# A change to a kernel

A Trainium2 kernel in Tile. Each change is traced through the code before it is run; then its result is given, and at the end why.

## The kernel

This version passes the check below.

~~~python
from contextlib import ExitStack
import numpy as np
import concourse.bass as bass
import concourse.tile as tile
from concourse import mybir
from concourse._compat import with_exitstack
F32 = mybir.dt.float32
BF16 = mybir.dt.bfloat16
AF = mybir.ActivationFunctionType
ALU = mybir.AluOpType
AX = mybir.AxisListType
PSUM = bass.MemoryType.PSUM
DRAM = bass.MemoryType.DRAM
P = 128
C = 8
H = W = 256
HB = 16
RB = H // HB
HP, WP = H + 2, W + 2
NPX = RB * W
NCH = NPX // 512
PW = 8
TY, TX = H // RB, W // PW
SY = TY + 1
SN = (TX + 2) * SY + 1
AT = SY + 1
RN = TX * SY - 1
RINGS = (
    (0, 16, PW - 1, PW, -SY, 1, 0),
    (16, 16, 0, PW, SY, 1, 0),
    (32, 8, (RB - 1) * PW, 1, -1 - SY, 3, SY),
    (56, 8, 0, 1, 1 - SY, 3, SY),
)
RING = 80
CP = 6
HALF = CP // 2
RQ = 4
BLOCK = 7.4
STEPS = 15
R_, EPS_, BETA_ = 3.9, 0.3, 0.15
FLOOR = -1.0e12
ROUND = 12582912.0
MAX_Q = 127.0
def window(ap, offset, dims):
    return bass.AP(ap.tensor, ap.offset + offset, [list(d) for d in dims])
@with_exitstack
def kernel_body(
    ctx, tc, x, patch, ring, taps, pick, wp, bp, wu, bu, wg1, wga, wgb, bg1, wg2, bg2, w1, b1, w2, b2, w3,
    w3h, eye, gavg, gavr, gsel, out,
):
    nc = tc.nc
    B = x.shape[0]
    keep = ctx.enter_context(tc.tile_pool(name="keep", bufs=1))
    dram = ctx.enter_context(tc.tile_pool(name="dram", bufs=1, space=DRAM))
    small = ctx.enter_context(tc.tile_pool(name="small", bufs=4))
    def const(pool, src, shape, name):
        t = pool.tile(shape, F32, name=name)
        nc.sync.dma_start(t, src)
        return t
    gavg_sb = const(keep, gavg, [P, P], "gavg_sb")
    gavr_sb = const(keep, gavr, [P, P], "gavr_sb")
    gsel_sb = const(keep, gsel, [P, 4], "gsel_sb")
    eye_sb = const(keep, eye, [P, P], "eye_sb")
    ones = keep.tile([P, P], F32, name="ones")
    nc.vector.memset(ones, 1.0)
    stat1 = keep.tile([P, B, 2], F32, name="stat1")
    peak1 = keep.tile([P, B], F32, name="peak1")
    x1_d = [dram.tile([P, NPX], F32, name=f"x1_d{b}") for b in range(B)]
    x3_d = [dram.tile([P, NPX], F32, name=f"x3_d{b}") for b in range(2)]
    def stats_parts(pool, bn, dst, avg, tag):
        mv = small.tile([P, 2], F32, name="mv")
        t = small.tile([P, 4], F32, name="t")
        u = small.tile([P, 4], F32, name="u")
        nc.vector.bn_aggr(mv, bn.rearrange("p a b -> p (a b)"))
        yield
        ps = pool.tile([P, 512], F32, name="ps", tag=tag)
        nc.tensor.matmul(ps[:, 0:1], avg, mv[:, 0:1], start=True, stop=True)
        nc.vector.tensor_copy(dst[:, 0:1], ps[:, 0:1])
        nc.vector.tensor_tensor(t[:, 0:1], mv[:, 0:1], dst[:, 0:1], ALU.subtract)
        nc.vector.tensor_tensor(t[:, 1:2], t[:, 0:1], t[:, 0:1], ALU.mult)
        nc.vector.tensor_tensor(t[:, 1:2], t[:, 1:2], mv[:, 1:2], ALU.add)
        yield
        ps2 = pool.tile([P, 512], F32, name="ps2", tag=tag)
        nc.tensor.matmul(ps2[:, 0:1], avg, t[:, 1:2], start=True, stop=True)
        nc.vector.tensor_scalar(u[:, 0:1], ps2[:, 0:1], 1e-5, None, ALU.add)
        yield
        nc.scalar.activation(u[:, 1:2], u[:, 0:1], AF.Sqrt)
        yield
        nc.vector.reciprocal(u[:, 2:3], u[:, 1:2])
        nc.vector.tensor_tensor(u[:, 2:3], u[:, 2:3], u[:, 0:1], ALU.mult)
        nc.vector.tensor_tensor(u[:, 3:4], u[:, 2:3], u[:, 1:2], ALU.add)
        nc.vector.tensor_scalar(u[:, 3:4], u[:, 3:4], 0.5, None, ALU.mult)
        nc.vector.reciprocal(dst[:, 1:2], u[:, 3:4])
    def group_stats(psum, bn, dst, avg):
        for _ in stats_parts(psum, bn, dst, avg, "ps"):
            pass
    def by_group(psum, st):
        sel = small.tile([P, 4, 2], F32, name="sel")
        for j in range(2):
            nc.vector.tensor_scalar(sel[:, :, j], gsel_sb, st[:, j : j + 1], None, ALU.mult)
        ps = psum.tile([P, 512], F32, name="ps")
        nc.tensor.matmul(ps[:, 0:8], ones, sel.rearrange("p a b -> p (a b)"), start=True, stop=True)
        got = small.tile([P, 4, 2], F32, name="got")
        nc.vector.tensor_copy(got.rearrange("p a b -> p (a b)"), ps[:, 0:8])
        return got
    def beside(queue, t, src, q):
        row, long = HB * WP, (HB - 1) * WP - 2
        for i, (p, to, at) in enumerate(((P - C, 1, 0), (0, 0, 1))):
            queue.dma_start(
                t[q + 24 * i : q + 24 * i + 24, :, :].rearrange("p k w -> p (k w)")[
                    :, to * WP : to * WP + long
                ],
                window(src, p * row + at * WP, [[row, C], [1, 3], [1, long]]),
            )
    def top(psum, t, name):
        m = small.tile([P, 1], F32, name=f"m_{name}")
        nc.vector.tensor_reduce(m, t, AX.X, ALU.max, apply_absolute_value=True)
        ps = psum.tile([P, 512], F32, name="ps")
        nc.tensor.matmul(ps[0:1, 0:P], m, eye_sb, start=True, stop=True)
        g = small.tile([1, 1], F32, name=f"g_{name}")
        nc.vector.tensor_reduce(g, ps[0:1, 0:P], AX.X, ALU.max)
        ps2 = psum.tile([P, 512], F32, name="ps2", tag="ps")
        nc.tensor.matmul(ps2[:, 0:1], ones[0:1, :], g, start=True, stop=True)
        got = keep.tile([P, 1], F32, name=f"top_{name}")
        nc.vector.tensor_copy(got, ps2[:, 0:1])
        return got
    with ExitStack() as es:
        wt = es.enter_context(tc.tile_pool(name="wt0", bufs=1))
        imp = es.enter_context(tc.tile_pool(name="im", bufs=2))
        qp = es.enter_context(tc.tile_pool(name="quarters", bufs=2))
        hp = es.enter_context(tc.tile_pool(name="h", bufs=3))
        ps_c = es.enter_context(tc.tile_pool(name="ps_c", bufs=3, space=PSUM))
        ps_n = es.enter_context(tc.tile_pool(name="ps_n", bufs=2, space=PSUM))
        psum = es.enter_context(tc.tile_pool(name="ps_a", bufs=3, space=PSUM))
        patch_sb = const(wt, patch, [P, CP, P], "patch_sb")
        ring_sb = const(wt, ring, [RING, CP, P], "ring_sb")
        taps_sb = const(wt, taps, [P, 9], "taps_sb")
        pick_sb = const(wt, pick, [P, P], "pick_sb")
        wp_sb = const(wt, wp, [72, P], "wp_sb")
        bp_sb = const(wt, bp, [P, 1], "bp_sb")
        wu_sb = const(wt, wu, [P, 4, 32], "wu_sb")
        bu_sb = const(wt, bu, [P, 1], "bu_sb")
        wg1_sb = const(wt, wg1, [P, 3, 3, P], "wg1_sb")
        wga_sb = const(wt, wga, [96, P], "wga_sb")
        wgb_sb = const(wt, wgb, [72, P], "wgb_sb")
        bg1_sb = const(wt, bg1, [P, 1], "bg1_sb")
        wg2_sb = const(wt, wg2, [P, P], "wg2_sb")
        bg2_sb = const(wt, bg2, [P, 1], "bg2_sb")
        for t in (patch_sb, ring_sb):
            flat = t.rearrange("p c m -> p (c m)")
            nc.vector.tensor_scalar(flat, flat, -R_ * (1.0 - BETA_) * EPS_, None, ALU.mult)
        nc.vector.tensor_scalar(taps_sb, taps_sb, -R_ * (1.0 - BETA_) * EPS_, None, ALU.mult)
        nc.vector.tensor_scalar(
            taps_sb[:, 4:5], taps_sb[:, 4:5], -R_ * (1.0 - BETA_) * (1.0 - EPS_), None, ALU.add
        )
        for c in range(CP):
            nc.vector.scalar_tensor_tensor(
                patch_sb[:, c, :], eye_sb, -R_ * (1.0 - BETA_) * (1.0 - EPS_), patch_sb[:, c, :],
                ALU.mult, ALU.add,
            )
        xbs = [wt.tile([P, RB, WP], F32, name=f"xb{i}") for i in range(2)]
        d2s = [wt.tile([P, RQ, W], F32, name=f"d2_{i}") for i in range(2)]
        nh = wt.tile([P, 8, WP], F32, name="nh")
        zero = wt.tile([C, WP], F32, name="zero")
        hbs = [wt.tile([72, 2, WP], F32, name=f"hb{i}") for i in range(2)]
        states = [wt.tile([P, HALF, SN], F32, name=f"state{i}") for i in range(2)]
        rings = [wt.tile([RING, HALF, SN], F32, name=f"rings{i}") for i in range(2)]
        flat = wt.tile([P, NPX], F32, name="flat")
        acc = wt.tile([P, RQ, W], F32, name="acc")
        sts = [[wt.tile([P, 2], F32, name=f"st{j}_{i}") for j in range(2)] for i in range(2)]
        strip = wt.tile([P, RQ + 2, WP], F32, name="strip")
        for t in (*xbs, nh, zero, *hbs, *states, *rings, strip):
            nc.gpsimd.memset(t, 0.0)
        xn_d = [dram.tile([C, HP, WP], F32, name=f"xn_d{i}") for i in range(3)]
        nr_d = [dram.tile([P, HB, WP], F32, name=f"nr_d{i}") for i in range(3)]
        cr_d = [dram.tile([P, HB, WP], F32, name=f"cr_d{i}") for i in range(3)]
        for t in xn_d:
            nc.sync.dma_start(
                window(t, 0, [[HP * WP, C], [(HP - 1) * WP, 2], [1, WP]]),
                nh[0:C, 0:2, :],
            )
        def inner(c):
            return states[c // HALF][:, c % HALF, AT : AT + TX * SY].rearrange("p (x y) -> p x y", y=SY)[:, :, 0:TY]
        def spread(half):
            long = (HALF - 1) * SN + RN
            state = states[half]
            row = state.ap[0][0]
            to = rings[half].rearrange("p c n -> p (c n)")
            for q, n, p, step, far, m, by in RINGS:
                at = p * row + AT + far
                dims = [[step * row, n]] + ([[by, m]] if m > 1 else []) + [[1, long]]
                nc.sync.dma_start(to[q : q + n * m, 0:long], window(state, at, dims))
        def edges():
            nc.sync.dma_start(strip[2:P, 0, 1 : 1 + W], strip[0 : P - 2, RQ, 1 : 1 + W])
            nc.sync.dma_start(strip[0 : P - 2, RQ + 1, 1 : 1 + W], strip[2:P, 1, 1 : 1 + W])
        def errands(b):
            four = [slice(r, r + 4) for r in range(0, RB, 4)]
            if b >= 0:
                xb = xbs[b % 2]
                for r in four:
                    nc.gpsimd.dma_start(
                        window(
                            xn_d[b % 3], (1 + r.start) * WP,
                            [[HP * WP, C], [RB * WP, HB], [1, 4 * WP]],
                        ),
                        xb[:, r, :].rearrange("p r w -> p (r w)"),
                    )
                    yield
            if b + 1 < B:
                xb, d2 = xbs[(b + 1) % 2], d2s[(b + 1) % 2]
                rows = x[b + 1].rearrange("c (k r) w -> (c k) r w", k=HB)
                for r in four:
                    nc.gpsimd.dma_start(xb[:, r, 1 : 1 + W], rows[:, r, :])
                    yield
                nc.gpsimd.dma_start(
                    d2.rearrange("p r w -> p (r w)"),
                    window(
                        x, ((b + 1) * C + CP) * H * W, [[RQ * W, H // RQ], [H * W, 2], [1, RQ * W]]
                    ),
                )
                yield
            if b >= 0:
                for r in four:
                    nc.gpsimd.dma_start(
                        window(
                            nr_d[b % 3], r.start // 4 * C * HB * WP,
                            [[WP, P], [4 * C * HB * WP, 4], [1, WP]],
                        ),
                        xbs[b % 2][:, r, :],
                    )
                    yield
            if b + 1 == B:
                return
            bn = small.tile([P, RB, 6], F32, name="bn0")
            for r in range(0, RB, 2):
                nc.vector.bn_stats(bn[:, r, :], xb[:, r, 1 : 1 + W])
                nc.vector.bn_stats(bn[:, r + 1, :], xb[:, r + 1, 1 : 1 + W])
                yield
            st, st2 = sts[(b + 1) % 2]
            for _ in stats_parts(ps_c, bn, st, gavg_sb, "psc"):
                yield
            yield
            ps = ps_c.tile([P, 512], F32, name="ps", tag="psc")
            nc.tensor.matmul(ps[:, 0:2], pick_sb, st, start=True, stop=True)
            nc.vector.tensor_copy(st2, ps[:, 0:2])
        def lattice(b, ahead):
            xb, d2 = xbs[b % 2], d2s[b % 2]
            st, st2 = sts[b % 2]
            xi = xb[:, :, 1 : 1 + W]
            own = strip[:, 1 : 1 + RQ, 1 : 1 + W]
            def tap(dy, dx):
                nc.vector.scalar_tensor_tensor(
                    acc, strip[:, dy : dy + RQ, dx : dx + W],
                    taps_sb[:, 3 * dy + dx : 3 * dy + dx + 1],
                    d2 if dy == 1 and dx == 0 else acc, ALU.mult, ALU.add,
                )
            nc.vector.tensor_scalar(
                flat.rearrange("p (x r w) -> p r x w", x=TX, r=RB),
                xi.rearrange("p r (x w) -> p r x w", w=PW),
                st[:, 0:1], st[:, 1:2], ALU.subtract, ALU.mult,
            )
            yield 5
            for t4 in range(TX // 4):
                ps = psum.tile([P, 512], F32, name="ps")
                for j in range(4):
                    nc.tensor.transpose(
                        ps[:, bass.ts(j, P)], flat[:, bass.ts(4 * t4 + j, P)], eye_sb
                    )
                nc.scalar.copy(flat[:, bass.ts(t4, 512)], ps)
                if t4 == 0:
                    nc.vector.tensor_scalar(
                        xi, xi, st[:, 0:1], st[:, 1:2], ALU.subtract, ALU.mult
                    )
                if t4 == 1:
                    nc.vector.tensor_scalar(
                        d2, d2, st2[:, 0:1], st2[:, 1:2], ALU.subtract, ALU.mult
                    )
                    nc.vector.scalar_tensor_tensor(own, d2, 1.0, d2, ALU.subtract, ALU.mult)
                    edges()
                yield 1
            dr = flat.rearrange("p (x c y) -> p c x y", x=TX, c=C)
            for c in range(CP):
                nc.vector.scalar_tensor_tensor(
                    inner(c), dr[:, c], 1.0, dr[:, c], ALU.subtract, ALU.mult
                )
                nc.scalar.mul(dr[:, c], dr[:, c], BETA_)
                if c == 0:
                    nc.scalar.mul(d2, d2, BETA_)
                if c % HALF == HALF - 1:
                    spread(c // HALF)
                yield 1.5
            yield 4
            for step in range(STEPS):
                for half in range(2):
                    mine = range(HALF * half, HALF * half + HALF)
                    pss = []
                    for c in mine:
                        ps = ps_c.tile([P, 512], F32, name="psc")
                        pss.append(ps.rearrange("p (x y) -> p x y", y=TY))
                        nc.tensor.matmul(pss[-1], patch_sb[:, c, :], inner(c), start=True, stop=False)
                    for c in mine:
                        nc.tensor.matmul(
                            pss[c % HALF], ring_sb[:, c, :],
                            rings[half][:, c % HALF, 0 : TX * SY].rearrange(
                                "p (x y) -> p x y", y=SY
                            )[:, :, 0:TY],
                            start=False, stop=True,
                        )
                    for c in mine:
                        nc.vector.scalar_tensor_tensor(
                            inner(c), pss[c % HALF], FLOOR, dr[:, c], ALU.max, ALU.add
                        )
                    for c in mine:
                        v = inner(c)
                        if step < STEPS - 1:
                            nc.vector.scalar_tensor_tensor(v, v, 1.0, v, ALU.subtract, ALU.mult)
                        else:
                            nc.vector.tensor_scalar(
                                dr[:, c], v, 0.0001, 1.0 - 0.0001, ALU.max, ALU.min
                            )
                    if step < STEPS - 1:
                        spread(half)
                    for dy in (1,) if half == 0 else (0, 2):
                        for dx in range(3):
                            tap(dy, dx)
                    if half == 1 and step < STEPS - 1:
                        nc.vector.tensor_scalar(acc, acc, FLOOR, None, ALU.max)
                        nc.vector.scalar_tensor_tensor(own, acc, 1.0, acc, ALU.subtract, ALU.mult)
                        edges()
                    if half == 1 and step == STEPS - 1:
                        nc.vector.tensor_scalar(own, acc, 0.0001, 1.0 - 0.0001, ALU.max, ALU.min)
                    next(ahead, None)
                    yield BLOCK
            for t4 in range(TX // 4):
                ps = psum.tile([P, 512], F32, name="ps")
                for j in range(4):
                    nc.tensor.transpose(
                        ps[:, bass.ts(j, P)], flat[:, bass.ts(4 * t4 + j, P)], eye_sb
                    )
                nc.vector.tensor_copy(
                    xb[0 : HB * CP, :, 1 + 32 * t4 : 33 + 32 * t4].rearrange(
                        "p r (x w) -> p r x w", w=PW
                    ),
                    ps[0 : HB * CP].rearrange("p (x r w) -> p r x w", x=4, r=RB),
                )
                yield 1
            for r in range(0, RB, 4):
                nc.gpsimd.dma_start(
                    window(
                        cr_d[b % 3], r // 4 * C * HB * WP,
                        [[WP, HB * CP], [4 * C * HB * WP, 4], [1, WP]],
                    ),
                    xb[0 : HB * CP, r : r + 4, :],
                )
            row = HB * WP
            for q in range(HB // RQ):
                for c in range(2):
                    at = (C * q + CP + c) * row
                    nc.sync.dma_start(
                        window(cr_d[b % 3], at, [[WP, HB], [4 * C * row, RQ], [1, WP]]),
                        window(
                            strip, (2 * q + c) * (RQ + 2) * WP + WP,
                            [[8 * (RQ + 2) * WP, HB], [WP, RQ], [1, WP]],
                        ),
                    )
        def beside_blocks(t, src, q, k0, n, slots):
            row = src.shape[1] * WP
            for i, (p, k) in enumerate(((P - C, k0 - 1), (0, k0 + 1))):
                to = t[q + 24 * i : q + 24 * i + 24, :, :].rearrange("p k w -> p (k w)")
                runs = []
                for j in range(n):
                    at = slots[k + j] if 0 <= k + j < HB else None
                    if runs and at is not None and runs[-1][2] is not None and at == runs[-1][2] + runs[-1][1]:
                        runs[-1][1] += 1
                    else:
                        runs.append([j, 1, at])
                for j, m, at in runs:
                    long = m * WP - 2
                    source, row_, start = (zero, WP, 0) if at is None else (src, row, p * row + at * WP)
                    nc.gpsimd.dma_start(
                        to[:, j * WP : j * WP + long],
                        window(source, start, [[row_, C], [1, 3], [1, long]]),
                    )
        place = [0]
        def gated():
            run = 8 * WP - 2
            SLOTS = [k % 8 for k in range(HB)]
            due = {}
            ims, sums = [], {}
            def load(n, half):
                b, r2 = divmod(n, NCH)
                im = imp.tile([72, 2, 8 * WP], F32, name="im")
                ims.append(im)
                for dy in range(3):
                    for k in range(2):
                        at = ((2 * r2 + k) * RB + 8 * half + dy) * WP
                        nc.gpsimd.dma_start(
                            im[24 * dy : 24 * dy + 24, k, 0:run],
                            window(xn_d[b % 3], at, [[HP * WP, C], [1, 3], [1, run]]),
                        )
                        yield
            def gate(n, quarter):
                b, r2 = divmod(n, NCH)
                k0 = 2 * r2
                if r2 % 2 == 0:
                    for name, t in (("xq", nr_d), ("cq", cr_d)):
                        quarter[name] = qp.tile([P, 4, WP], F32, name=name)
                        nc.gpsimd.dma_start(quarter[name], t[b % 3][:, k0 : k0 + 4, :])
                    quarter["ha"] = qp.tile([96, 4, WP], F32, name="ha")
                    for q, t in ((0, nr_d), (48, cr_d)):
                        beside_blocks(quarter["ha"], t[b % 3], q, k0, 4, range(HB))
                xc = hp.tile([P, 2, W], F32, name="xc", bufs=2)
                for k in range(2):
                    for j in range(4):
                        at = b * C * H * W + ((k0 + k) * RB + j) * W
                        nc.gpsimd.dma_start(
                            xc[32 * j : 32 * j + 32, k, :],
                            window(x, at, [[4 * W, 4], [H * W, C], [1, W]]),
                        )
                yield 0
                xq, cq, ha = (
                    quarter[i][:, 2 * (r2 % 2) : 2 * (r2 % 2) + 2, :] for i in ("xq", "cq", "ha")
                )
                pg = ps_n.tile([P, 512], F32, name="pg", tag="pn")
                o = pg.rearrange("p (k w) -> p k w", w=W)
                for s, src in enumerate((xq, cq, nh[:, k0 % 8 : k0 % 8 + 2, :])):
                    for dx in range(3):
                        nc.tensor.matmul(
                            o, wg1_sb[:, s, dx, :], src[:, :, dx : dx + W],
                            start=s == dx == 0, stop=False,
                        )
                    yield 2.6
                nc.tensor.matmul(o, wga_sb, ha[:, :, 0:W], start=False, stop=False)
                nc.tensor.matmul(o, wgb_sb, hbs[r2 % 2][:, :, 0:W], start=False, stop=True)
                g1 = hp.tile([P, 512], F32, name="g1", tag="gt", bufs=2)
                nc.scalar.activation(g1, pg, AF.Relu, bias=bg1_sb)
                yield 1.7
                pq = psum.tile([P, 512], F32, name="pq", tag="ps")
                nc.tensor.matmul(pq, wg2_sb, g1, start=True, stop=True)
                gt = hp.tile([P, 2, W], F32, name="gt", tag="gt", bufs=2)
                nc.scalar.activation(gt.rearrange("p r w -> p (r w)"), pq, AF.Sigmoid, bias=bg2_sb)
                yield 0.9
                if r2 == 0:
                    sums[b] = (
                        small.tile([P, NCH, 6], F32, name="bn"),
                        small.tile([P, 2, NCH], F32, name="ext"),
                    )
                bn, ext = sums[b]
                ci = cq[:, :, 1 : 1 + W]
                ni = nh[:, k0 % 8 : k0 % 8 + 2, 1 : 1 + W]
                df = hp.tile([P, 2, W], F32, name="df", bufs=1)
                nc.vector.tensor_tensor(df, ci, ni, ALU.subtract)
                nc.vector.tensor_tensor(gt, gt, df, ALU.mult)
                nc.vector.tensor_tensor(gt, gt, ni, ALU.add)
                nc.vector.tensor_tensor(xc, xc, gt, ALU.add)
                flat = xc.rearrange("p k w -> p (k w)")
                nc.vector.bn_stats(bn[:, r2, :], flat)
                nc.vector.tensor_reduce(ext[:, 0, r2 : r2 + 1], flat, AX.X, ALU.max)
                nc.vector.tensor_reduce(ext[:, 1, r2 : r2 + 1], flat, AX.X, ALU.min)
                nc.gpsimd.dma_start(x1_d[b][:, bass.ts(r2, 512)], flat)
                yield 0
                if r2 < NCH - 1:
                    return
                st = stat1[:, b, :]
                for _ in stats_parts(ps_c, bn, st, gavr_sb, "psc"):
                    yield 0
                ext2 = small.tile([P, 2], F32, name="ext2")
                nc.vector.tensor_reduce(ext2[:, 0:1], ext[:, 0, :], AX.X, ALU.max)
                nc.vector.tensor_reduce(ext2[:, 1:2], ext[:, 1, :], AX.X, ALU.min)
                nc.vector.tensor_scalar(ext2, ext2, st[:, 0:1], st[:, 1:2], ALU.subtract, ALU.mult)
                nc.vector.tensor_reduce(
                    peak1[:, b : b + 1], ext2, AX.X, ALU.max, apply_absolute_value=True
                )
                yield 0
            def close(n, pn):
                r2 = n % NCH
                nc.scalar.activation(
                    nh[:, 2 * r2 % 8 : 2 * r2 % 8 + 2, 1 : 1 + W],
                    pn.rearrange("p (k w) -> p k w", w=W), AF.Sigmoid, bias=bu_sb,
                )
                if r2 > 0:
                    beside_blocks(hbs[(r2 - 1) % 2], nh, 0, 2 * r2 - 2, 2, SLOTS)
                if r2 == NCH - 1:
                    beside_blocks(hbs[r2 % 2], nh, 0, 2 * r2, 2, SLOTS)
            def pieces(batch):
                for g in due.pop(batch, ()):
                    w = next(g, None)
                    if w is not None:
                        due.setdefault(batch + 1, []).append(g)
                        yield w
            late = []
            def second():
                n, pn, four = late.pop()
                for hh, r in four:
                    i, q = divmod(r, 4)
                    nc.tensor.matmul(
                        pn[32 * q : 32 * q + 32, :], wu_sb[:, i, :], hh,
                        start=i == 0, stop=i == 3,
                    )
                if four[-1][1] == RB - 1:
                    close(n, pn)
            batch, quarter = 0, None
            for half in range(2):
                for _ in load(0, half):
                    pass
            coming = iter(())
            for n in range(B * NCH):
                place[0] = n
                if n % 2 == 0:
                    quarter = {}
                due.setdefault(batch + 6, []).append(gate(n, quarter))
                for half in range(2):
                    im = ims.pop(0)
                    for rows in ((0, 1, 2, 3), (4, 5, 6, 7)):
                        four = []
                        for i, j in enumerate(rows):
                            ph = psum.tile([P, 512], F32, name="ph", tag="ps")
                            nc.tensor.matmul(
                                ph.rearrange("p (k w) -> p k w", w=W), wp_sb,
                                im[:, :, j * WP : j * WP + W], start=True, stop=True,
                            )
                            hh = hp.tile([P, 512], F32, name="hh", bufs=6)
                            nc.scalar.activation(hh, ph, AF.Relu, bias=bp_sb)
                            four.append((hh, 8 * half + j))
                            next(coming, None)
                            if i % 2 == 0:
                                next(coming, None)
                            if i == 1 and late:
                                second()
                                yield 1.9
                            yield 0.87
                        if half == 0 and rows[0] == 0:
                            pn = ps_n.tile([P, 512], F32, name="pn")
                        late.append((n, pn, four))
                        yield from pieces(batch)
                        batch += 1
                    coming = load(n + 1, half) if n + 1 < B * NCH else iter(())
            second()
            yield 1.9
            while due:
                yield from pieces(batch)
                batch += 1
        with tc.manual_schedule():
            rest, left = gated(), 0.0
            for _ in errands(-1):
                pass
            for b in range(B):
                ahead = errands(b)
                for gap in lattice(b, ahead):
                    if b > 0:
                        left += gap
                        while left > 0 and place[0] < b * NCH:
                            left -= next(rest)
                        left = min(left, 0.0)
                for _ in ahead:
                    pass
            for _ in rest:
                pass
    with ExitStack() as es:
        wt = es.enter_context(tc.tile_pool(name="wt1", bufs=1))
        two = es.enter_context(tc.tile_pool(name="two", bufs=2))
        psum = es.enter_context(tc.tile_pool(name="ps_b", bufs=3, space=PSUM))
        ps_v = es.enter_context(tc.tile_pool(name="ps_v", bufs=5, space=PSUM))
        w1_sb = const(wt, w1, [P, 4, P], "w1_sb")
        b1_sb = const(wt, b1, [P, 1], "b1_sb")
        w2_sb = const(wt, w2, [P, 4, P], "w2_sb")
        b2_sb = const(wt, b2, [P, 1], "b2_sb")
        w3_sb = const(wt, w3, [P, 5, P], "w3_sb")
        w3h_sb = const(wt, w3h, [72, 2, P], "w3h_sb")
        w1f = w1_sb.rearrange("p a b -> p (a b)")
        sc = wt.tile([P, 4], F32, name="sc")
        for j, m in ((0, top(psum, peak1, "x")), (1, top(psum, w1f, "w"))):
            nc.vector.reciprocal(sc[:, j : j + 1], m)
            nc.vector.tensor_scalar(sc[:, j : j + 1], sc[:, j : j + 1], MAX_Q, None, ALU.mult)
        nc.vector.tensor_tensor(sc[:, 2:3], sc[:, 0:1], sc[:, 1:2], ALU.mult)
        nc.vector.reciprocal(sc[:, 3:4], sc[:, 2:3])
        def quantize(dst, t, s):
            nc.vector.tensor_scalar(t, t, s, MAX_Q, ALU.mult, ALU.min)
            nc.vector.tensor_scalar(t, t, -MAX_Q, ROUND, ALU.max, ALU.add)
            nc.scalar.activation(dst, t, AF.Copy, bias=-ROUND)
        w1_bf = wt.tile([P, 4, P], BF16, name="w1_bf")
        quantize(w1_bf.rearrange("p a b -> p (a b)"), w1f, sc[:, 1:2])
        qh = wt.tile([P, HB, WP], BF16, name="qh")
        qb = wt.tile([72, HB, WP], BF16, name="qb")
        xh = wt.tile([P, HB, WP], F32, name="xh")
        xb2 = wt.tile([72, HB, WP], F32, name="xb2")
        xr = wt.tile([P, 2, C, W + 4], F32, name="xr")
        xr2 = wt.tile([72, C, W + 4], F32, name="xr2")
        for t in (qh, qb, xh, xb2, xr, xr2):
            nc.gpsimd.memset(t, 0.0)
        def conv3(src, near, w, i):
            ps = ps_v.tile([P, 512], F32, name="psv")
            o = ps.rearrange("p (k w) -> p k w", w=W)
            for dx in range(3):
                nc.tensor.matmul(
                    o, w[:, dx, :], src[:, 2 * i : 2 * i + 2, dx : dx + W],
                    start=dx == 0, stop=False,
                )
            nc.tensor.matmul(
                o, w[0:72, 3, :], near[:, 2 * i : 2 * i + 2, 0:W], start=False, stop=True
            )
            return ps
        def layer1(b):
            x1 = two.tile([P, NPX], F32, name="x1")
            nc.gpsimd.dma_start(x1, x1_d[b])
            for k in range(4):
                t = two.tile([P, 1024], F32, name="tq")
                nc.vector.tensor_scalar(
                    t, x1[:, bass.ts(k, 1024)], stat1[:, b, 0:1], stat1[:, b, 1:2],
                    ALU.subtract, ALU.mult,
                )
                quantize(
                    qh[:, 4 * k : 4 * k + 4, 1 : 1 + W],
                    t.rearrange("p (r w) -> p r w", w=W), sc[:, 0:1],
                )
            beside(nc.sync, qb, qh, 0)
            x2 = two.tile([P, NPX], F32, name="x2")
            bn = small.tile([P, NCH, 6], F32, name="bn")
            for i in range(NCH):
                ps = conv3(qh, qb, w1_bf, i)
                c = x2[:, bass.ts(i, 512)]
                nc.scalar.activation(c, ps, AF.Identity, bias=b1_sb, scale=sc[:, 3:4])
                nc.vector.tensor_tensor(c, c, x1[:, bass.ts(i, 512)], ALU.add)
                nc.vector.bn_stats(bn[:, i, :], c)
            st = small.tile([P, 2], F32, name="st2")
            group_stats(psum, bn, st, gavr_sb)
            return x2, st
        def layer2(b, x2, st):
            nc.vector.tensor_scalar(
                xh[:, :, 1 : 1 + W], x2.rearrange("p (k w) -> p k w", w=W),
                st[:, 0:1], st[:, 1:2], ALU.subtract, ALU.mult,
            )
            beside(nc.sync, xb2, xh, 0)
            bn = small.tile([P, NCH, 6], F32, name="bn")
            for i in range(NCH):
                ps = conv3(xh, xb2, w2_sb, i)
                c = x2[:, bass.ts(i, 512)]
                nc.vector.scalar_tensor_tensor(c, ps, b2_sb, c, ALU.add, ALU.add)
                nc.vector.bn_stats(bn[:, i, :], c)
            x3 = x3_d[b % 2]
            nc.gpsimd.dma_start(x3, x2)
            st3 = small.tile([P, 2], F32, name="st3")
            group_stats(psum, bn, st3, gavr_sb)
            gs = by_group(psum, st3)
            y = two.tile([P, 2, C, W], F32, name="y")
            for k in range(HB):
                for i in range(4):
                    m = RB * (k % 8) + 4 * i
                    nc.gpsimd.dma_start(
                        y[m : m + 4, k // 8, :, :],
                        window(x3, i * C * NPX + k * W, [[4 * C * NPX, 4], [NPX, C], [1, W]]),
                    )
            return y, gs
        def layer3(b, y, gs):
            for g in range(4):
                for k in range(2):
                    nc.vector.tensor_scalar(
                        xr[:, k, 2 * g : 2 * g + 2, 2 : 2 + W], y[:, k, 2 * g : 2 * g + 2, :],
                        gs[:, g, 0:1], gs[:, g, 1:2], ALU.subtract, ALU.mult,
                    )
            wide = C * (W + 4)
            for k, p, other in ((0, 0, 1), (1, P - 2, 0)):
                nc.sync.dma_start(
                    xr2[10 * k : 10 * k + 10].rearrange("p c w -> p (c w)")[:, 0 : wide - 4],
                    window(xr, (2 * p + other) * wide, [[2 * wide, 2], [1, 5], [1, wide - 4]]),
                )
            for g in range(4):
                for k in range(2):
                    ps = ps_v.tile([P, 512], F32, name="psv")
                    o = ps.rearrange("p (c w) -> p c w", w=W)
                    for dx in range(5):
                        nc.tensor.matmul(
                            o, w3_sb[:, dx, :], xr[:, k, 2 * g : 2 * g + 2, dx : dx + W],
                            start=dx == 0, stop=False,
                        )
                    nc.tensor.matmul(
                        o, w3h_sb[:, k, :], xr2[:, 2 * g : 2 * g + 2, 0:W],
                        start=False, stop=True,
                    )
                    c = y[:, k, 2 * g : 2 * g + 2, :]
                    nc.vector.tensor_tensor(c, o, c, ALU.add)
            for k in range(2):
                nc.sync.dma_start(
                    out[b, :, k * P : (k + 1) * P, :].rearrange("c p w -> p c w"), y[:, k, :, :]
                )
        twos, threes = {}, {}
        for b in range(B + 3):
            if b >= 3:
                layer3(b - 3, *threes.pop(b - 3))
            if 1 <= b <= B:
                threes[b - 1] = layer2(b - 1, *twos.pop(b - 1))
            if b < B:
                twos[b] = layer1(b)
def laid_out(inputs):
    f = np.float32
    K = inputs["L0_conv_K_local"]
    rows = np.arange(P)
    w3 = np.zeros((P, 5, P), f)
    w3h = np.zeros((72, 2, P), f)
    k5 = inputs["L3_conv_weight"][0, 0]
    patch = np.zeros((P, CP, P), f)
    ring = np.zeros((RING, CP, P), f)
    for m in rows:
        for dy in range(3):
            for dx in range(3):
                y, x = m // PW + dy - 1, m % PW + dx - 1
                far = (-SY if x < 0 else SY if x >= PW else 0) + (-1 if y < 0 else y >= RB)
                p = y % RB * PW + x % PW
                if far == 0:
                    patch[p, :, m] = K[:CP, 0, dy, dx]
                for q, n, p0, step, far0, count, by in RINGS:
                    for j in range(count):
                        i, off = divmod(p - p0, step)
                        if far0 + j * by == far and off == 0 and 0 <= i < n:
                            ring[q + i * count + j, :, m] = K[:CP, 0, dy, dx]
    for dy in range(5):
        for m in rows:
            k = m + dy - 2
            if k < 0:
                w3h[10 + 5 * (k + 2) : 15 + 5 * (k + 2), 1, m] = k5[dy]
            elif k >= P:
                w3h[5 * (k - P) : 5 * (k - P) + 5, 0, m] = k5[dy]
            else:
                w3[k, :, m] = k5[dy]
    def on_rows(w):
        o, i = w.shape[:2]
        a = np.zeros((RB, i, 3, RB, o), f)
        for r in range(RB):
            for dy in range(3):
                if 0 <= r + dy - 1 < RB:
                    a[r + dy - 1, :, :, r, :] = w[:, :, dy, :].transpose(1, 2, 0)
        turn = np.arange(RB) % 4 * 4 + np.arange(RB) // 4
        return a[turn][:, :, :, turn].reshape(RB * i, 3, RB * o)
    def beside(w):
        o, i = w.shape[:2]
        a = np.zeros((2, i, 3, RB, o), f)
        a[0, :, :, 0, :] = w[:, :, 0, :].transpose(1, 2, 0)
        a[1, :, :, RB - 1, :] = w[:, :, 2, :].transpose(1, 2, 0)
        return a.reshape(6 * i, RB * o)
    def whole(w):
        a = np.zeros((P, 4, P), f)
        a[:, 0:3] = on_rows(w)
        a[0 : 6 * w.shape[1], 3] = beside(w)
        return a
    def per_row(v):
        return np.tile(v, RB)[:, None]
    Wg1 = inputs["L0_conv_Wg1"]
    parts = [Wg1[:, C * s : C * s + C] for s in range(3)]
    wgb = np.zeros((72, P), f)
    wgb[0:48] = beside(parts[2])
    wu = np.zeros((P, 4, 4, C), f)
    for r in range(4):
        wu[:, r, r] = inputs["L0_conv_Wu"][:, :, 0, 0].T
    wg2 = np.zeros((RB, C, RB, C), f)
    for r in range(RB):
        wg2[r, :, r, :] = inputs["L0_conv_Wg2"][:, :, 0, 0].T
    pair = np.arange(P) % C // 2
    gavr = (pair[:, None] == pair).astype(f) / f(32)
    gavg = np.zeros((P, P), f)
    gsel = np.zeros((P, 4), f)
    for g in range(4):
        gavg[32 * g : 32 * g + 32, 32 * g : 32 * g + 32] = 1 / 32
        gsel[2 * g, g] = 1
    arrays = dict(
        x=inputs["x"],
        patch=patch,
        ring=ring,
        taps=np.tile(K[CP:, 0].reshape(2, 9), (P // 2, 1)),
        pick=np.repeat((np.arange(P) == HB * CP)[:, None], P, 1).astype(f),
        wp=inputs["L0_conv_Wp"].transpose(2, 1, 3, 0).reshape(72, P),
        bp=inputs["L0_conv_bp"][:, None],
        wu=wu.reshape(P, 4, 4 * C),
        bu=per_row(inputs["L0_conv_bu"]),
        wg1=np.stack([on_rows(w) for w in parts], 1),
        wga=np.concatenate([beside(w) for w in parts[:2]]),
        wgb=wgb,
        bg1=per_row(inputs["L0_conv_bg1"]),
        wg2=wg2.reshape(P, P),
        bg2=per_row(inputs["L0_conv_bg2"]),
        w1=whole(inputs["L1_conv_weight"]),
        b1=per_row(inputs["L1_conv_bias"]),
        w2=whole(inputs["L2_conv_weight"]),
        b2=per_row(inputs["L2_conv_bias"]),
        w3=w3,
        w3h=w3h,
        eye=np.eye(P, dtype=f),
        gavg=gavg,
        gavr=gavr,
        gsel=gsel,
    )
    return {k: np.ascontiguousarray(v) for k, v in arrays.items()}
def program(arrays):
    import concourse.bacc as bacc
    nc = bacc.Bacc("TRN2", target_bir_lowering=False, num_devices=1)
    args = {
        name: nc.dram_tensor(f"in_{name}", a.shape, F32, kind="ExternalInput").ap()
        for name, a in arrays.items()
    }
    out = nc.dram_tensor("out", arrays["x"].shape, F32, kind="ExternalOutput").ap()
    with tile.TileContext(nc) as tc:
        kernel_body(tc, **args, out=out)
    return nc
def kernel(**inputs):
    from concourse.bass_utils import run_bass_kernel_spmd
    arrays = laid_out({k: np.asarray(v) for k, v in inputs.items()})
    nc = program(arrays)
    r = run_bass_kernel_spmd(nc, [{f"in_{k}": a for k, a in arrays.items()}], core_ids=[0])
    return r.results[0]["out"]
~~~

## The check

Each version is built for the chip and then run in the instruction-level simulator with its race detector on. The run must end, and the outputs must be finite and agree with the reference within bounds. A version can fail by a data race, a semaphore race, a deadlock, NaN or inf, wrong values, a read of memory that it has not written, or a refusal by the build. The simulator fills memory that was never written with NaN and refuses most reads of bytes that still belong to an earlier tile. Tile gives a tile its slot at its first write; tiles of one tag take their slots in the order in which the code first writes them, while other ready work may be reordered; a deadlock over slots is found when the kernel is built.

## Change 1, to the kernel above

~~~diff
--- before.py
+++ after.py
@@ -35,7 +35,7 @@
 CP = 6
 HALF = CP // 2
 RQ = 4
-BLOCK = 7.4
+BLOCK = 6.5
 STEPS = 15
 R_, EPS_, BETA_ = 3.9, 0.3, 0.15
 FLOOR = -1.0e12
@@ -45,7 +45,7 @@
     return bass.AP(ap.tensor, ap.offset + offset, [list(d) for d in dims])
 @with_exitstack
 def kernel_body(
-    ctx, tc, x, patch, ring, taps, pick, wp, bp, wu, bu, wg1, wga, wgb, bg1, wg2, bg2, w1, b1, w2, b2, w3,
+    ctx, tc, x, patch, ring, taps, kern, pick, wp, bp, wu, bu, wg1, wga, wgb, bg1, wg2, bg2, w1, b1, w2, b2, w3,
     w3h, eye, gavg, gavr, gsel, out,
 ):
     nc = tc.nc
@@ -66,7 +66,7 @@
     stat1 = keep.tile([P, B, 2], F32, name="stat1")
     peak1 = keep.tile([P, B], F32, name="peak1")
     x1_d = [dram.tile([P, NPX], F32, name=f"x1_d{b}") for b in range(B)]
-    x3_d = [dram.tile([P, NPX], F32, name=f"x3_d{b}") for b in range(2)]
+    x3_d = [dram.tile([C, H, W], F32, name=f"x3_d{b}") for b in range(2)]
     def stats_parts(pool, bn, dst, avg, tag):
         mv = small.tile([P, 2], F32, name="mv")
         t = small.tile([P, 4], F32, name="t")
@@ -135,6 +135,7 @@
         patch_sb = const(wt, patch, [P, CP, P], "patch_sb")
         ring_sb = const(wt, ring, [RING, CP, P], "ring_sb")
         taps_sb = const(wt, taps, [P, 9], "taps_sb")
+        kern_sb = const(wt, kern, [P, CP, 9], "kern_sb")
         pick_sb = const(wt, pick, [P, P], "pick_sb")
         wp_sb = const(wt, wp, [72, P], "wp_sb")
         bp_sb = const(wt, bp, [P, 1], "bp_sb")
@@ -153,6 +154,14 @@
         nc.vector.tensor_scalar(
             taps_sb[:, 4:5], taps_sb[:, 4:5], -R_ * (1.0 - BETA_) * (1.0 - EPS_), None, ALU.add
         )
+        lift = wt.tile([P, CP], F32, name="lift")
+        nc.vector.tensor_reduce(lift, kern_sb, AX.X, ALU.add)
+        nc.vector.tensor_scalar(
+            lift, lift, 0.25 * R_ * (1.0 - BETA_) * EPS_, 0.25 * R_ * (1.0 - BETA_) * (1.0 - EPS_),
+            ALU.mult, ALU.add,
+        )
+        minus = wt.tile([P, 1], F32, name="minus")
+        nc.vector.memset(minus, -0.5)
         for c in range(CP):
             nc.vector.scalar_tensor_tensor(
                 patch_sb[:, c, :], eye_sb, -R_ * (1.0 - BETA_) * (1.0 - EPS_), patch_sb[:, c, :],
@@ -169,9 +178,12 @@
         acc = wt.tile([P, RQ, W], F32, name="acc")
         sts = [[wt.tile([P, 2], F32, name=f"st{j}_{i}") for j in range(2)] for i in range(2)]
         strip = wt.tile([P, RQ + 2, WP], F32, name="strip")
-        for t in (*xbs, nh, zero, *hbs, *states, *rings, strip):
+        for t in (*xbs, nh, zero, *hbs, strip):
             nc.gpsimd.memset(t, 0.0)
+        for t in (*states, *rings):
+            nc.gpsimd.memset(t, 0.25)
         xn_d = [dram.tile([C, HP, WP], F32, name=f"xn_d{i}") for i in range(3)]
+        xr_d = [dram.tile([P, HB, W], F32, name=f"xr_d{i}") for i in range(3)]
         nr_d = [dram.tile([P, HB, WP], F32, name=f"nr_d{i}") for i in range(3)]
         cr_d = [dram.tile([P, HB, WP], F32, name=f"cr_d{i}") for i in range(3)]
         for t in xn_d:
@@ -235,6 +247,14 @@
             for r in range(0, RB, 2):
                 nc.vector.bn_stats(bn[:, r, :], xb[:, r, 1 : 1 + W])
                 nc.vector.bn_stats(bn[:, r + 1, :], xb[:, r + 1, 1 : 1 + W])
+                if r < 8:
+                    nc.gpsimd.dma_start(
+                        window(
+                            xr_d[(b + 1) % 3], r // 2 * C * HB * W,
+                            [[W, P], [4 * C * HB * W, 4], [1, W]],
+                        ),
+                        xb[:, 2 * r : 2 * r + 4, 1 : 1 + W],
+                    )
                 yield
             st, st2 = sts[(b + 1) % 2]
             for _ in stats_parts(ps_c, bn, st, gavg_sb, "psc"):
@@ -280,10 +300,10 @@
                 yield 1
             dr = flat.rearrange("p (x c y) -> p c x y", x=TX, c=C)
             for c in range(CP):
-                nc.vector.scalar_tensor_tensor(
-                    inner(c), dr[:, c], 1.0, dr[:, c], ALU.subtract, ALU.mult
-                )
-                nc.scalar.mul(dr[:, c], dr[:, c], BETA_)
+                nc.scalar.activation(inner(c), dr[:, c], AF.Square, bias=minus)
+                nc.scalar.activation(
+                    dr[:, c], dr[:, c], AF.Identity, bias=lift[:, c : c + 1], scale=BETA_
+                )
                 if c == 0:
                     nc.scalar.mul(d2, d2, BETA_)
                 if c % HALF == HALF - 1:
@@ -307,19 +327,13 @@
                             start=False, stop=True,
                         )
                     for c in mine:
-                        nc.vector.scalar_tensor_tensor(
-                            inner(c), pss[c % HALF], FLOOR, dr[:, c], ALU.max, ALU.add
-                        )
-                    for c in mine:
-                        v = inner(c)
-                        if step < STEPS - 1:
-                            nc.vector.scalar_tensor_tensor(v, v, 1.0, v, ALU.subtract, ALU.mult)
-                        else:
+                        ps = pss[c % HALF]
+                        nc.vector.scalar_tensor_tensor(ps, ps, FLOOR, dr[:, c], ALU.max, ALU.add)
+                    if step == STEPS - 1:
+                        for c in mine:
                             nc.vector.tensor_scalar(
-                                dr[:, c], v, 0.0001, 1.0 - 0.0001, ALU.max, ALU.min
+                                dr[:, c], pss[c % HALF], 0.0001, 1.0 - 0.0001, ALU.max, ALU.min
                             )
-                    if step < STEPS - 1:
-                        spread(half)
                     for dy in (1,) if half == 0 else (0, 2):
                         for dx in range(3):
                             tap(dy, dx)
@@ -329,8 +343,15 @@
                         edges()
                     if half == 1 and step == STEPS - 1:
                         nc.vector.tensor_scalar(own, acc, 0.0001, 1.0 - 0.0001, ALU.max, ALU.min)
+                    held.append(half)
+                    yield 1.7
+                    if step < STEPS - 1:
+                        for c in mine:
+                            nc.scalar.activation(inner(c), pss[c % HALF], AF.Square, bias=minus)
+                        spread(half)
+                    held.clear()
                     next(ahead, None)
-                    yield BLOCK
+                    yield BLOCK - 1.7
             for t4 in range(TX // 4):
                 ps = psum.tile([P, 512], F32, name="ps")
                 for j in range(4):
@@ -381,6 +402,7 @@
                         to[:, j * WP : j * WP + long],
                         window(source, start, [[row_, C], [1, 3], [1, long]]),
                     )
+        held = []
         place = [0]
         def gated():
             run = 8 * WP - 2
@@ -410,13 +432,7 @@
                     for q, t in ((0, nr_d), (48, cr_d)):
                         beside_blocks(quarter["ha"], t[b % 3], q, k0, 4, range(HB))
                 xc = hp.tile([P, 2, W], F32, name="xc", bufs=2)
-                for k in range(2):
-                    for j in range(4):
-                        at = b * C * H * W + ((k0 + k) * RB + j) * W
-                        nc.gpsimd.dma_start(
-                            xc[32 * j : 32 * j + 32, k, :],
-                            window(x, at, [[4 * W, 4], [H * W, C], [1, W]]),
-                        )
+                nc.gpsimd.dma_start(xc, xr_d[b % 3][:, k0 : k0 + 2, :])
                 yield 0
                 xq, cq, ha = (
                     quarter[i][:, 2 * (r2 % 2) : 2 * (r2 % 2) + 2, :] for i in ("xq", "cq", "ha")
@@ -462,7 +478,11 @@
                 if r2 < NCH - 1:
                     return
                 st = stat1[:, b, :]
-                for _ in stats_parts(ps_c, bn, st, gavr_sb, "psc"):
+                parts = stats_parts(ps_c, bn, st, gavr_sb, "psc")
+                more = True
+                while more:
+                    if not held:
+                        more = next(parts, parts) is None
                     yield 0
                 ext2 = small.tile([P, 2], F32, name="ext2")
                 nc.vector.tensor_reduce(ext2[:, 0:1], ext[:, 0, :], AX.X, ALU.max)
@@ -527,7 +547,7 @@
                                 next(coming, None)
                             if i == 1 and late:
                                 second()
-                                yield 1.9
+                                yield 1.05
                             yield 0.87
                         if half == 0 and rows[0] == 0:
                             pn = ps_n.tile([P, 512], F32, name="pn")
@@ -536,7 +556,7 @@
                         batch += 1
                     coming = load(n + 1, half) if n + 1 < B * NCH else iter(())
             second()
-            yield 1.9
+            yield 1.05
             while due:
                 yield from pieces(batch)
                 batch += 1
@@ -638,18 +658,20 @@
                 nc.vector.scalar_tensor_tensor(c, ps, b2_sb, c, ALU.add, ALU.add)
                 nc.vector.bn_stats(bn[:, i, :], c)
             x3 = x3_d[b % 2]
-            nc.gpsimd.dma_start(x3, x2)
+            for r in range(RB):
+                m = r % 4 * 4 + r // 4
+                nc.gpsimd.dma_start(
+                    window(x3, r * W, [[H * W, C], [RB * W, HB], [1, W]]),
+                    x2[C * m : C * m + C, :].rearrange("p (k w) -> p k w", w=W),
+                )
             st3 = small.tile([P, 2], F32, name="st3")
             group_stats(psum, bn, st3, gavr_sb)
             gs = by_group(psum, st3)
             y = two.tile([P, 2, C, W], F32, name="y")
-            for k in range(HB):
-                for i in range(4):
-                    m = RB * (k % 8) + 4 * i
-                    nc.gpsimd.dma_start(
-                        y[m : m + 4, k // 8, :, :],
-                        window(x3, i * C * NPX + k * W, [[4 * C * NPX, 4], [NPX, C], [1, W]]),
-                    )
+            for k in range(2):
+                nc.gpsimd.dma_start(
+                    y[:, k, :, :], window(x3, k * P * W, [[W, P], [H * W, C], [1, W]])
+                )
             return y, gs
         def layer3(b, y, gs):
             for g in range(4):
@@ -766,6 +788,7 @@
         patch=patch,
         ring=ring,
         taps=np.tile(K[CP:, 0].reshape(2, 9), (P // 2, 1)),
+        kern=np.tile(K[:CP, 0].reshape(1, CP, 9), (P, 1, 1)),
         pick=np.repeat((np.arange(P) == HB * CP)[:, None], P, 1).astype(f),
         wp=inputs["L0_conv_Wp"].transpose(2, 1, 3, 0).reshape(72, P),
         bp=inputs["L0_conv_bp"][:, None],
~~~

### Trace

1. Hunks, in order.
 - `BLOCK` 7.4 to 6.5: pacing only.
 - New argument `kern`; tile `kern_sb` [128,6,9].
 - `x3_d` becomes [C,H,W].
 - New tiles `lift` [128,6] and `minus` [128,1].
 - `states` and `rings` are filled with 0.25 instead of 0.
 - New DRAM tiles `xr_d` ×3, written in `errands`.
 - `lattice`: ACT `Square` makes the state, `dr` gains `lift`, DVE works in place in the `psc` banks, and a yield falls while those banks are live.
 - `held` list; `gate` reads `xr_d`; the final statistics are guarded by `held`.
 - `second()` costs 1.05.
 - `layer2`: 16 row stores, two loads of `y`.
 - `laid_out`: `kern`.

2. Algebra of the new state. The old state was s = v² − v; now `Square(v − 0.5)` = s + 0.25. The weights sum to −R(1−β)[(1−ε) + ε·ΣK], so each PSUM result is shifted by −0.25·R(1−β)[(1−ε)+εΣK]. `lift` is ΣK × 0.25R(1−β)ε + 0.25R(1−β)(1−ε), the exact opposite, and `dr` = β·dr + lift adds it. ΣK comes from `kern_sb`, loaded raw from `K[:CP,0]` and never scaled, with channel c in column c. The signs agree.

3. Do border cells keep the identity? Outside the image s is 0, so the cell must hold 0.25. The memset gives 0.25 to every cell, and `inner(c)` writes only x·17 + 0..15 from AT = 18, so separators and outer columns stay 0.25. `spread` copies from AT + far; the smallest offset is 18 − 18 = 0 and the largest end is 36 + 2·579 + 543 = 1737 = 3·579, inside the row. The rings thus receive 0.25 at the borders too. `strip` still uses s itself and is still zeroed.

4. Start and last step. `Square` reads `dr[:, c]` before the Identity overwrites it, and Tile orders the pair. FLOOR applies to the unlifted sum, a difference of order one against 1e12. At the last step `dr` takes max 0.0001, min 0.9999 of the PSUM value, which is v. Rounding differs from before at the 1e-8 level and 15 chaotic steps amplify it; the earlier form rounded at comparable size, so a change of order is a modest risk only.

5. Operands. `scalar_tensor_tensor(ps, ps, FLOOR, dr[:, c], ...)` has one PSUM input and one SBUF input, fp32 out to PSUM. The Trainium skill's PSUM page permits one PSUM tensor input to VectorE and 4-byte writes. All 512 columns were written by the matmuls. ACT then reads the bank; Tile puts a wait after DVE's write, so no two engines share the bank at once. `minus` is memset and `lift` reduced before use. `tensor_reduce` over X turns [128,6,9] into [128,6].

6. Slots of `psc`: three, all taken by `pss` while `yield 1.7` lets `gated` run. Could a fourth `psc` be first written there, ahead of the `Square` that frees one? Users are `stats_parts` in `errands` and in `gate`. `errands` advances by `next(ahead, None)` after `held.clear()`. `gate` advances `parts` only under `if not held`. Each advance writes its `ps` and emits its reader before the next yield, so none stays open. No slot cycle forms.

7. Does the guard spin? While held, `gate` yields 0, but `pieces` requeues it for batch + 1 and `gated` goes on to matmuls worth 0.87 each, so `left` falls. `next(parts, parts) is None` is true for a bare yield and false once exhausted. In the tail `while due`, `held` is empty, since each half clears it. `held = []` is run before any generator starts.

8. `xr_d` contents. Iteration r = 0, 2, 4, 6 stores `xb` rows 2r..2r+3, that is quads q = 0..3, at q·C·HB·W with row step 4·C·HB·W. Row 4q+j, channel c, block k lands at ((4j+q)·8+c)·16+k lines, so partition 8(4j+q)+c, the layout the removed loads gave (32j + 8q + c). The largest line is 1536+384+127 = 2047 of 2048. `xb` is raw at that point, normalized only in the following lattice, and that write waits on the DMA read.

9. Lifetime of `xr_d`, three slots. Image i+3 is written in `errands(i+2)`, a lattice earlier than `nr_d` is. Is image i fully read by then? Lattice gaps: 5+8+9+4+30·6.5+8 = 229. `gated` per image: 8·(13.92+4.2+10.4) = 228.2, so it keeps pace. The last `xc` of image i is loaded at batch 4n+6, about 20 units into lattice i+2. The write comes at the 14th `next(ahead)` (4+4+1+4 before it), about 26+13·6.5 = 110 units in. The read precedes the write with room. In the first trip, `errands(-1)` writes slot 0 well before image 0 is gated in lattice 1.

10. `x3_d`. For row r, m = r%4·4 + r//4 is the 4×4 transpose, its own inverse, so partitions 8m..8m+7 hold row r. The destination r·W + c·HW + k·16·W covers all 256 rows as k and r run. The load takes row k·128+p for partition p, which is what the old `m`, `k // 8` pattern gave. DRAM dependences are Tile's.

11. Space in phase one, bytes per partition, small tiles rounded to 32: `wt` 123712 (with 288 new), `im` 33024, quarters 24768, `hp` 22528, `keep` about 2528, `small` about 4096. That sums to about 210656 against about 208 KiB. It fits by some 2.2 KB. PSUM stays at 3+2+3 banks.

12. Weighing. The riskiest new access is the `psc` banks live across a yield, closed by `if not held:` and by `held.clear()` before `next(ahead, None)`. Next is the shorter `xr_d` lifetime, closed by the pacing count of step 9. Residual doubt lies in chaotic rounding and the tight space. The forecast is a pass.

Verdict before the run: it passes the check (chance of passing: 87 in 100).

### Result

The version passed the check. It also gave the right result on a Trainium2 chip.

## Why change 1 passed

A near version deadlocked:

~~~text
DeadlockException: Deadlock detected!
Tile ps_2725 (needed by I-2726, InstMatmult from kernel.py::77) is waiting for a slot of tag 'psc' of pool 'ps_c' (bufs=3); all of that tag's slots are held by psc_2710, psc_2712, psc_2714.
Tile im_2813 (needed by I-2814, InstDMACopy from kernel.py::416) is waiting for a slot of tag 'im' (without tag= or offset=, a tile's tag is its name) of pool 'im' (bufs=2); all of that tag's slots are held by im_2568, im_2692.
If the tiles on a line above must be live at the same time, raise bufs= for their tag or give some of them another tag.
  line 822, in kernel: nc = program(arrays)
  line 816, in program: with tile.TileContext(nc) as tc:
~~~

From that version to this one:

~~~diff
--- before.py
+++ after.py
@@ -344,5 +344,5 @@
                     if half == 1 and step == STEPS - 1:
                         nc.vector.tensor_scalar(own, acc, 0.0001, 1.0 - 0.0001, ALU.max, ALU.min)
-                    next(ahead, None)
+                    held.append(half)
                     yield 1.7
                     if step < STEPS - 1:
@@ -350,4 +350,6 @@
                             nc.scalar.activation(inner(c), pss[c % HALF], AF.Square, bias=minus)
                         spread(half)
+                    held.clear()
+                    next(ahead, None)
                     yield BLOCK - 1.7
             for t4 in range(TX // 4):
@@ -401,4 +403,5 @@
                         window(source, start, [[row_, C], [1, 3], [1, long]]),
                     )
+        held = []
         place = [0]
         def gated():
@@ -476,5 +479,9 @@
                     return
                 st = stat1[:, b, :]
-                for _ in stats_parts(ps_c, bn, st, gavr_sb, "psc"):
+                parts = stats_parts(ps_c, bn, st, gavr_sb, "psc")
+                more = True
+                while more:
+                    if not held:
+                        more = next(parts, parts) is None
                     yield 0
                 ext2 = small.tile([P, 2], F32, name="ext2")
~~~

The change keeps three `psc` banks live across `yield 1.7`: `Square` reads `pss` only afterwards, and the tag has three slots. It holds because `held.clear()` and then `next(ahead, None)` come after the `Square` loop, and `gate` advances `parts` only under `if not held:`. A fourth `psc` tile is therefore first written after the readers of the earlier three have been issued. In the last step, which has no `Square`, DVE reads the banks before the yield.

The near version ran `next(ahead, None)` before the yield and left `gate` unguarded. Its message names `ps_2725`, needed by a matmul, with all slots held by `psc_2710`, `psc_2712`, `psc_2714`. If ids run consecutively, six tile and patch-matmul ids, three ring matmuls, three DVE operations and three taps of half 0 end at 2724, so `ps_2725` follows at once: likely the call from `errands`. It falls on the 23rd advance, step 11 half 0.

The waiting `im` tile suggests the rest of the cycle, likely: `ph` matmuls issued during the yield sit behind the blocked matmul, their Relu activations wait for them, and `Square` sits behind those on ScalarE. The rule comes from the message: all slots of the tag are held. The pairing is read from the code.

The trace in hindsight. Step 6 decided it: it asked whether a fourth `psc` could be written ahead of the `Square` and closed this with the lines in which the near version differs. Step 6 says "Users are `stats_parts` in `errands` and in `gate`"; there is a third user besides the blocks themselves, the `pick_sb` matmul in `errands`, advanced by the same `ahead`, so the closure stands. The recount confirms 1737 in step 3, 2047 in step 8, 229 and about 228.2 in step 9, and about 210656 bytes in step 11, where `B` is not printed and the `keep` size is an estimate. The pass on the simulator and chip settles the doubts about rounding and space.

To carry over. When a change keeps all slots of a PSUM tag live across a generator yield under `tc.manual_schedule()`, list every user of that tag that can be emitted, before or during the yield, ahead of the readers that free the slots, and check that each is held back until the code has issued those readers, or raise `bufs=` or give some of them another tag.
